# A change to a kernel

A Trainium2 kernel in Tile for eight cores. Each change is traced through the code before it is run; then its result is given, and at the end why.

## The inputs

From the reference program:

~~~python
kernel_name = 'mk_sandwich_d1_jaxref_r8_547120'
~~~

The reference program's inputs, by name, type and shape, before any split over the cores:

~~~text
L0_attn_hidden_states: bfloat16 [1, 1024, 512]
L0_attn_in_proj_w: bfloat16 [18560, 512]
L0_attn_conv_w: bfloat16 [10240, 1, 4]
L0_attn_conv_b: bfloat16 [10240]
L0_attn_dt_bias: bfloat16 [128]
L0_attn_A_log: bfloat16 [128]
L0_attn_D: bfloat16 [128]
L0_attn_norm_w: bfloat16 [8192]
L0_attn_out_proj_w: bfloat16 [512, 8192]
L0_ffn_w_gate: bfloat16 [1376, 512]
L0_ffn_w_up: bfloat16 [1376, 512]
L0_ffn_w_down: bfloat16 [512, 1376]
~~~

## The kernel

This version passes the check below.

~~~python
import numpy as np
import ml_dtypes
import concourse.tile as tile
import concourse.bass as bass
from concourse import mybir
BF = mybir.dt.bfloat16
F32 = mybir.dt.float32
AF = mybir.ActivationFunctionType
OP = mybir.AluOpType
ALL = [list(range(8))]
PSUM = bass.MemoryType.PSUM
EIGHT = ("core_a", "core_b", "hbm")
NC = 8
H = 16
EPS = 1e-5
MAGIC = 12582912.0
NI = 11
NDIAG = (2, 1)
EARLY = [0, 1, 2, 3, 4]
CT_ = 0.5 - 2.0 ** -17
def input_shard_spec():
    return {
        "L0_attn_dt_bias": (EIGHT,),
        "L0_attn_A_log": (EIGHT,),
        "L0_attn_D": (EIGHT,),
        "L0_attn_norm_w": (EIGHT,),
        "L0_attn_out_proj_w": (None, EIGHT),
        "L0_ffn_w_gate": (EIGHT, None),
        "L0_ffn_w_up": (EIGHT, None),
        "L0_ffn_w_down": (EIGHT, None),
    }
def _consts():
    ident = np.eye(128, dtype=np.float32)
    sel = np.zeros((128, 240), np.float32)
    for p in range(128):
        sel[p, 112 + p % 16] = 1.0
    mov = np.zeros((128, 4, 128), np.float32)
    vb = np.zeros((128, 4, 32), np.float32)
    for j in range(4):
        for s in range(3):
            vb[:, j, 12 + s] = 1.0
            for h in range(4):
                mov[32 * j + 4 * s + h, h, :] = 1.0
    pen_s = np.zeros((4, 32, 128), np.float32)
    pen_m = np.zeros((4, 32, 4, 128), np.float32)
    for b in range(32):
        for i in range(4):
            pen_s[:, b, 4 * b + i] = 2.0 ** (36 * i)
            if i < 3:
                pen_m[:, b, :, 4 * b + i] = -(2.0 ** (14 - 36 * (i + 1)))
        pen_m[:, b, :, 0:4 * b] = -(2.0 ** 17)
    cat = np.concatenate([ident, sel, pen_m.reshape(128, 512), vb.reshape(128, 128), pen_s.reshape(128, 128),
                          mov.reshape(128, 512)], axis=1)
    tri = np.triu(np.ones((128, 128), np.float32))
    return cat.astype(ml_dtypes.bfloat16), np.concatenate([tri, np.ones((128, 128), np.float32)], axis=1)
def kernel(tc, ins, outs):
    nc = tc.nc
    v, sc, gp, pe, sy = nc.vector, nc.scalar, nc.gpsimd, nc.tensor, nc.sync
    x_d = ins["L0_attn_hidden_states"]
    w_d = ins["L0_attn_in_proj_w"]
    cw_d = ins["L0_attn_conv_w"]
    cb_d = ins["L0_attn_conv_b"]
    out_d = outs[0]
    cbf, cf32 = _consts()
    cbf_d = nc.inline_tensor(cbf, name="cst_bf")
    cf_d = nc.inline_tensor(cf32, name="cst_f32")
    from contextlib import ExitStack
    with ExitStack() as es:
        P1 = es.enter_context(tc.tile_pool(name="one", bufs=1))
        PW = es.enter_context(tc.tile_pool(name="work", bufs=2))
        PX = es.enter_context(tc.tile_pool(name="px", bufs=5))
        PLm = es.enter_context(tc.tile_pool(name="plm", bufs=8))
        PM = es.enter_context(tc.tile_pool(name="pm", bufs=8, space=PSUM))
        ph1 = ExitStack()
        PB = ph1.enter_context(tc.tile_pool(name="ph1", bufs=1))
        PC = ph1.enter_context(tc.tile_pool(name="cacc", bufs=8))
        def mt():
            return PM.tile([128, 512], F32, name="m", tag="m")
        def tt():
            return mt()[:].bitcast(BF)
        pid = sy.partition_id()
        ET = mybir.EngineType
        ms = ExitStack()
        ms.enter_context(tc.manual_schedule())
        xo = PW.tile([128, 512], BF, name="xo", tag="z")
        sy.dma_start(out=xo[:], in_=x_d[0, bass.ds(pid * 128, 128), :])
        cst = P1.tile([128, 1136], BF, name="cst")
        sc.dma_start(out=cst[:], in_=cbf_d[:, 0:1136])
        ident = cst[:, 0:128]
        sel = cst[:, 128:368]
        pen_m = cst[:, 368:880]
        vbc = cst[:, 880:1008]
        pen_s = cst[:, 1008:1136]
        sm = P1.tile([128, 3, 16], BF, name="sm")
        for i, n in enumerate(("dt_bias", "A_log", "D")):
            sc.dma_start(out=sm[:, i, :], in_=ins["L0_attn_" + n][:].unsqueeze(0).to_broadcast([128, 16]))
        apid = sc.partition_id()
        cwb = PB.tile([128, 10, 4], BF, name="cwb")
        cbb = PB.tile([128, 10], BF, name="cbb")
        for (j0, n, r0) in ((8, 1, apid * 128 + 8192), (9, 1, apid * 128 + 9216), (0, 8, apid * 1024)):
            sc.dma_start(out=cwb[:, j0:j0 + n, :], in_=cw_d[bass.ds(r0, 128 * n), :, :].rearrange("(t p) o k -> p t (o k)", p=128))
            sc.dma_start(out=cbb[:, j0:j0 + n], in_=cb_d[bass.ds(r0, 128 * n)].rearrange("(t p) -> p t", p=128))
        cf = P1.tile([128, 256], F32, name="cf")
        sc.dma_start(out=cf[:], in_=cf_d[:, :])
        tri, ones = cf[:, 0:128], cf[:, 128:256]
        natw = P1.tile([128, 18, 512], BF, name="natw", tag="WgT")
        slot = [0]
        def load_w(row0, n):
            t = natw[:, slot[0]:slot[0] + 2, :]
            slot[0] += 2
            sy.dma_start(out=t[:, 0:n, :], in_=w_d[bass.ds(row0, 128 * n), :].rearrange("(t p) d -> p t d", p=128))
            return t
        nat = {}
        nat["bc"] = natw[:, 16:18, :]
        sy.dma_start(out=nat["bc"][:, 0, :], in_=w_d[bass.ds(pid * 128 + 16384, 128), :])
        sy.dma_start(out=nat["bc"][:, 1, :], in_=w_d[bass.ds(pid * 128 + 17408, 128), :])
        ndt = PW.tile([16, 512], BF, name="ndt", tag="xw")
        sy.dma_start(out=ndt[:], in_=w_d[bass.ds(pid * 16 + 18432, 16), :])
        nat["x0"] = load_w(pid * 1024 + 8192, 2)
        for i in range(1, 4):
            nat["x%d" % i] = load_w(pid * 1024 + 8192 + 256 * i, 2)
        for i in range(4):
            nat["g%d" % i] = load_w(pid * 1024 + 256 * i, 2)
        nwb = PB.tile([128, 8], BF, name="nwb")
        sc.dma_start(out=nwb[:], in_=ins["L0_attn_norm_w"][:].rearrange("(t p) -> p t", p=128))
        def stats(src, n, nm):
            st = PW.tile([128, v.BN_STATS_DIM], F32, name="st" + nm, tag="st")
            mv = PW.tile([128, v.BN_AGGR_DIM], F32, name="mv" + nm, tag="mv")
            v.bn_stats(st[0:n, :], src)
            v.bn_aggr(mv[0:n, :], st[0:n, :])
            return mv
        mhalf = P1.tile([128, 1], F32, name="mhalf")
        v.memset(mhalf[:], -0.5)
        oneb = P1.tile([128, 1], BF, name="oneb")
        v.memset(oneb[:], 1.0)
        def rstd(out, var):
            v.tensor_scalar(out, var, EPS, None, OP.add)
            return gp.tensor_tensor(out, out, mhalf[0:out.shape[0], :], OP.pow)
        mv = stats(xo[:], 128, "a")
        rs = PW.tile([128, 1], F32, name="rs", tag="rs")
        first_pow = rstd(rs[:], mv[:, 1:2])
        ho = PW.tile([128, 512], BF, name="ho", tag="z")
        first_ho = v.tensor_scalar(ho[:], xo[:], mv[:, 0:1], rs[:], OP.subtract, OP.mult)
        pt = tt()
        for k in range(4):
            pe.transpose(pt[:, 128 * k:128 * k + 128], ho[:, 128 * k:128 * k + 128], ident)
        hTm = PW.tile([128, 512], BF, name="hTm", tag="xw")
        first_hTm = v.tensor_copy(hTm[:], pt[:, 0:512])
        hT = PB.tile([128, 8, 512], BF, name="hT")
        with tc.collective(replica_groups=ALL, shared_outs=[hT[:]], sems=1) as cc:
            inc = cc.remote_dma_broadcast_einops(hT[:], hTm[:], remote_sem=cc.sems[0], repeat="R p f -> S p R f")
            cc.wait_inc(cc.sems[0], inc, acquire=[hT[:]])
        hTv = hT[:].rearrange("p r (k t) -> p r k t", k=4)
        cw = P1.tile([128, 10, 4], F32, name="cw")
        cb = P1.tile([128, 10], F32, name="cb")
        nw = P1.tile([128, 8], F32, name="nw")
        smf = P1.tile([128, 3, 16], F32, name="smf")
        DI = P1.tile([128, 16, 128], BF, name="DI")
        vbig = PB.tile([128, 8, 128], BF, name="vbig", tag="dg")
        Dl = P1.tile([128, 16], BF, name="Dl")
        sc.copy(smf[:], sm[:])
        gp.tensor_copy(vbig[:], vbc.unsqueeze(1).to_broadcast([128, 8, 128]))
        WT = PB.tile([128, 18, 4, 128], BF, name="WT")
        def wtrans(src, j, n, eng):
            p = tt()
            for t in range(n):
                for k in range(4):
                    pe.transpose(p[:, (t * 4 + k) * 128:(t * 4 + k + 1) * 128], src[:, t, 128 * k:128 * k + 128], ident)
            dst = WT[:, j:j + n, :, :].rearrange("p a k c -> p (a k c)")
            if eng:
                sc.copy(dst, p[:, 0:n * 512])
            else:
                v.tensor_copy(dst, p[:, 0:n * 512])
        def wx(i, eng):
            wtrans(nat["x%d" % i], 2 * i, 2, eng)
        def wg(i, eng):
            wtrans(nat["g%d" % i], 10 + 2 * i, 2, eng)
        xpre = PB.tile([128, 10, 516], BF, name="xpre")
        halo = PB.tile([128, 10, 3], BF, name="halo")
        v.memset(xpre[:, :, 0:3], 0.0)
        BT = PB.tile([128, 512], BF, name="BT")
        CT = P1.tile([128, 1024], BF, name="CT")
        Btok = P1.tile([128, 8, 128], BF, name="Btok")
        xtok = {}
        Gm = P1.tile([128, 8, 128], BF, name="Gm")
        acc = {}
        def proj(j, hf):
            ps = mt()
            for k in range(4):
                pe.matmul(ps[:], WT[:, j, k, :], hTv[:, 4 * hf:4 * hf + 4, k, :], start=(k == 0), stop=(k == 3))
            return ps
        def UP(j, hf):
            ps = proj(j, hf)
            sc.copy(xpre[:, j, 3:515], ps[:])
        def UC(j, hf, part=(0, 4)):
            k0 = 0 if j >= 8 else NDIAG[hf]
            if part[0] == 0:
                if j >= 8:
                    acc[j, hf] = BT[:] if j == 8 else CT[:, 512 * hf:512 * hf + 512]
                else:
                    acc[j, hf] = PC.tile([128, 512], BF, name="ca", tag="ca")[:]
            a = acc[j, hf]
            for k in range(max(k0, part[0]), part[1]):
                if k == k0:
                    v.tensor_scalar(a, xpre[:, j, k:k + 512], cw[:, j, k:k + 1], cb[:, j:j + 1], OP.mult, OP.add)
                else:
                    v.scalar_tensor_tensor(a, xpre[:, j, k:k + 512], cw[:, j, k:k + 1], a, OP.mult, OP.add)
        WdtT = PB.tile([128, 4, 16], BF, name="WdtT")
        p = tt()
        for k in range(4):
            pe.transpose(p[:, 16 * k:16 * k + 16], ndt[:, 128 * k:128 * k + 128], ident[0:16, 0:16])
        v.tensor_copy(WdtT[:].rearrange("p k c -> p (k c)"), p[:, 0:64])
        wtrans(nat["bc"], 8, 2, 0)
        wx(0, 0)
        Aneg = P1.tile([128, 16], F32, name="Aneg")
        sc.activation(Aneg[:], smf[:, 1, :], AF.Exp)
        v.tensor_scalar(Aneg[:], Aneg[:], -1.0, None, OP.mult)
        wx(1, 1)
        sc.copy(cw[:], cwb[:])
        sc.copy(cb[:], cbb[:])
        pd = mt()
        for c in range(NC):
            for k in range(4):
                pe.matmul(pd[:, 16 * c:16 * c + 16], hTv[:, c, k, :], WdtT[:, k, :], start=(k == 0), stop=(k == 3))
        def small(nm):
            return (P1 if nm in ("dec", "wdt") else PB).tile([128, 128], F32, name=nm)
        def c8(t):
            return t[:].rearrange("p (c h) -> p c h", c=8)
        dtr, dta, dtv, adt = small("dtr"), small("dta"), small("dtv"), small("adt")
        acs, tot, dec, wdt, vv = (small(n) for n in ("acs", "tot", "dec", "wdt", "vv"))
        v.tensor_tensor(c8(dtr), pd[:, 0:128].rearrange("p (c h) -> p c h", c=8),
                        smf[:, 0, :].unsqueeze(1).to_broadcast([128, 8, 16]), OP.add)
        v.tensor_copy(Dl[:], smf[:, 2, :])
        UP(8, 0)
        sc.activation(dta[:], dtr[:], AF.Abs)
        sc.activation(dta[:], dta[:], AF.Exp, scale=-1.0)
        UP(9, 0)
        wx(2, 0)
        UC(8, 0, (0, 2))
        sc.activation(dta[:], dta[:], AF.Ln, bias=1.0)
        v.scalar_tensor_tensor(dtv[:], dtr[:], 0.0, dta[:], OP.max, OP.add)
        v.tensor_tensor(c8(adt), c8(dtv), Aneg[:].unsqueeze(1).to_broadcast([128, 8, 16]), OP.mult)
        v.tensor_scalar(vv[:], dtv[:], 1e-30, None, OP.max)
        UP(0, 0)
        pa = mt()
        pe.matmul(pa[:, 0:128], tri, adt[:], start=True, stop=True)
        pe.matmul(pa[:, 128:256], ones, adt[:], start=True, stop=True)
        sc.activation(vv[:], vv[:], AF.Ln)
        UC(8, 0, (2, 4))
        UP(1, 0)
        wx(3, 1)
        UP(2, 0)
        stat = PB.tile([128, 8, 128], BF, name="stat")
        acs3 = PB.tile([128, 3, 128], BF, name="acs3")
        mov = P1.tile([128, 8, 512], BF, name="mov", tag="gate1")
        for j in range(4):
            sy.dma_start(out=mov[32 * j:32 * j + 12, :, :],
                         in_=cbf_d[32 * j:32 * j + 12, 1136:1648].unsqueeze(1).to_broadcast([12, 8, 512]))
        def split(src, put):
            cur = src
            for s in range(3):
                put(s, cur)
                if s < 2:
                    nb = PW.tile([128, 128], BF, name="nb", tag="nb")
                    nr = PW.tile([128, 128], F32, name="nr", tag="nr")
                    v.tensor_copy(nb[:], cur[:])
                    v.tensor_tensor(nr[:], cur[:], nb[:], OP.subtract)
                    cur = nr
        def put_v(s, cur):
            v.tensor_copy(vbig[:].rearrange("p c (j r) -> p c j r", j=4)[:, :, :, 4 * s:4 * s + 4],
                          cur[:].rearrange("p (c j h) -> p c j h", c=8, j=4))
        def put_a(s, cur):
            v.tensor_copy(acs3[:, s, :].rearrange("p (j c h) -> p c j h", c=8, j=4),
                          cur[:].rearrange("p (c j h) -> p c j h", c=8, j=4))
        v.tensor_copy(acs[:], pa[:, 0:128])
        split(acs, put_a)
        UP(3, 0)
        p = tt()
        for s in range(3):
            pe.transpose(p[:, 128 * s:128 * s + 128], acs3[:, s, :], ident)
        aT = PB.tile([128, 3, 128], BF, name="aT")
        v.tensor_tensor(vv[:], vv[:], acs[:], OP.subtract)
        v.tensor_copy(aT[:].rearrange("p s l -> p (s l)"), p[:, 0:384])
        aD = nc.dram_tensor("aD", [128, 3, 128], BF)
        sy.dma_start(out=aD[:, :, :], in_=aT[:])
        for j in range(4):
            sy.dma_start(out=mov[32 * j + 12:32 * j + 15, :, :].rearrange("s c (h l) -> s (c h) l", h=4),
                         in_=aD[32 * j:32 * j + 32, :, :].rearrange("a s l -> s a l"))
        v.tensor_copy(tot[:], pa[:, 128:256])
        split(vv, put_v)
        v.tensor_tensor(wdt[:], tot[:], acs[:], OP.subtract)
        ub = PB.tile([128, 128], BF, name="ub")
        sc.activation(ub[:], acs[:], AF.Exp)
        sc.activation(dec[:], tot[:], AF.Exp)
        sc.activation(wdt[:], wdt[:], AF.Exp)
        UP(4, 0)
        UC(9, 0)
        p = tt()
        for c in range(NC):
            pe.transpose(p[:, 128 * c:128 * c + 128], vbig[:, c, :], ident)
        v.tensor_copy(stat[:].rearrange("p c s -> p (c s)"), p[:])
        p = tt()
        pe.transpose(p[:, 0:128], ub[:], ident)
        uT = PB.tile([128, 128], BF, name="uT")
        v.tensor_copy(uT[:], p[:, 0:128])
        v.tensor_tensor(wdt[:], wdt[:], dtv[:], OP.mult)
        uD = nc.dram_tensor("uD", [128, 128], BF)
        sy.dma_start(out=uD[:, :], in_=uT[:])
        UP(5, 0)
        UC(0, 0)
        UP(6, 0)
        UC(1, 0)
        Ls = {}
        lastf = [None, None, None]
        def act(out, src, f):
            if lastf[0] != f:
                lastf[0], lastf[2] = f, lastf[1]
            if lastf[2] is None:
                lastf[1] = sc.activation(out, src, f)
            else:
                with tc.issue_after(lastf[2].ins):
                    lastf[1] = sc.activation(out, src, f)
        def decay(c):
            es_ = [mt() for _ in range(4)]
            Ls[c] = PLm.tile([128, 16, 128], BF, name="L", tag="L")
            for j, e in enumerate(es_):
                q = slice(32 * j, 32 * j + 32)
                pe.matmul(e[:], pen_s[q, :], pen_m[q, :], start=True, stop=False, tile_position=(32 * j, 0))
            for j, e in enumerate(es_):
                pe.matmul(e[:], stat[32 * j:32 * j + 15, c, :], mov[32 * j:32 * j + 15, c, :],
                          start=False, stop=True, tile_position=(32 * j, 0))
            for j, e in enumerate(es_):
                act(Ls[c][:, 4 * j:4 * j + 4, :].rearrange("p h l -> p (h l)"), e[:], AF.Exp)
        gp.tensor_tensor(DI[:], ident.unsqueeze(1).to_broadcast([128, 16, 128]),
                         Dl[:].unsqueeze(2).to_broadcast([128, 16, 128]), OP.mult)
        mx = max(NDIAG)
        dg = PB.tile([128, 8, mx, 128], BF, name="dg", tag="dg")
        for j in range(8):
            for k in range(mx):
                gp.tensor_scalar(dg[:, j, k, :], ident, cw[:, j, k:k + 1], None, OP.mult)
        def silu(out, src):
            return act(out, src, AF.Silu)
        def BC(hf):
            o = 512 * hf
            silu(BT[:], BT[:])
            silu(CT[:, o:o + 512], CT[:, o:o + 512])
            p = tt()
            for c in range(4):
                pe.transpose(p[:, 128 * c:128 * c + 128], BT[:, 128 * c:128 * c + 128], ident)
            v.tensor_copy(Btok[:, 4 * hf:4 * hf + 4, :].rearrange("p c s -> p (c s)"), p[:, 0:512])
            pg = mt()
            for c in range(4):
                q = o + 128 * c
                pe.matmul(pg[:, 128 * c:128 * c + 128], BT[:, 128 * c:128 * c + 128], CT[:, q:q + 128], start=True, stop=True)
            v.tensor_copy(Gm[:, 4 * hf:4 * hf + 4, :].rearrange("p c s -> p (c s)"), pg[:])
        def XT(c):
            hf, o = c // 4, 128 * (c % 4)
            nd = NDIAG[hf]
            xtok[c] = PX.tile([128, 1024], BF, name="xt", tag="xt")
            for g in range(2):
                ps = mt()
                for jj in range(4):
                    j = 4 * g + jj
                    q = slice(128 * jj, 128 * jj + 128)
                    pe.matmul(ps[:, q], acc[j, hf][:, 128 * (c % 4):128 * (c % 4) + 128], ident, start=True, stop=(nd == 0))
                    for k in range(nd):
                        pe.matmul(ps[:, q], xpre[:, j, o + k:o + k + 128], dg[:, j, k, :], start=False, stop=(k == nd - 1))
                silu(xtok[c][:, 512 * g:512 * g + 512], ps[:])
        gates = [None, None]
        def GT(j, hf):
            if gates[hf] is None:
                gates[hf] = P1.tile([128, 8, 512], BF, name="gate%d" % hf, tag="gate%d" % hf)
            ps = proj(10 + j, hf)
            silu(gates[hf][:, j, :], ps[:])
        WoT = P1.tile([128, 8, 512], BF, name="WoT")
        won = []
        wonb = P1.tile([128, 8, 512], BF, name="wonb", tag="gate0")
        def WOL():
            for i in range(4):
                won.append(wonb[:, 2 * i:2 * i + 2, :])
                sy.dma_start(out=won[i].rearrange("p a b -> p (a b)"), in_=ins["L0_attn_out_proj_w"][128 * i:128 * i + 128, :])
        def WO(jj):
            p = tt()
            for a in range(2):
                j = 2 * jj + a
                for i in range(4):
                    pe.transpose(p[:, (4 * a + i) * 128:(4 * a + i + 1) * 128],
                                 won[i].rearrange("p a b -> p (a b)")[:, 128 * j:128 * j + 128], ident)
            for a in range(2):
                j = 2 * jj + a
                v.tensor_scalar(WoT[:, j, :], p[:, 512 * a:512 * a + 512], nw[:, j:j + 1], None, OP.mult)
        recv = [P1.tile([128, 514], BF, name="recv%d" % c) for c in range(NC)]
        cus, states, zs, sqs = {}, {}, {}, {}
        def h64(ap):
            return ap.rearrange("p (h e) -> p h e", e=64)
        def CL(c):
            cus[c] = PW.tile([128, 16, 128], BF, name="cu", tag="cu")
            sy.dma_start(out=cus[c][:].rearrange("p h l -> p (h l)"),
                         in_=uD[16 * c:16 * c + 16, :].rearrange("h l -> (h l)").unsqueeze(0).to_broadcast([128, 2048]))
        def MC(c):
            M = Ls[c]
            v.tensor_tensor(M[:], M[:], Gm[:, c, :].unsqueeze(1).to_broadcast([128, 16, 128]), OP.mult)
            if c > 0:
                cu = cus[c]
                v.tensor_tensor(cu[:], cu[:], CT[:, 128 * c:128 * c + 128].unsqueeze(1).to_broadcast([128, 16, 128]), OP.mult)
        def ST(c):
            if c >= NC - 1:
                return
            xw = PW.tile([128, 1024], BF, name="xw", tag="xw")
            gp.tensor_tensor(h64(xw[:]), h64(xtok[c][:]),
                             wdt[:, 16 * c:16 * c + 16].unsqueeze(2).to_broadcast([128, 16, 64]), OP.mult)
            new = PW.tile([128, 1024], BF, name="state", tag="state")
            if c > 0:
                sd = P1.tile([128, 1024], BF, name="sd", tag="sd")
                gp.tensor_tensor(h64(sd[:]), h64(states[c - 1][:]),
                                 dec[:, 16 * c:16 * c + 16].unsqueeze(2).to_broadcast([128, 16, 64]), OP.mult)
            for g in range(2):
                s5 = slice(512 * g, 512 * g + 512)
                pS = mt()
                pe.matmul(pS[:], Btok[:, c, :], xw[:, s5], start=True, stop=True)
                if c > 0:
                    v.tensor_tensor(new[:, s5], pS[:], sd[:, s5], OP.add)
                else:
                    v.tensor_copy(new[:, s5], pS[:])
            states[c] = new
        def Y(c):
            hf, cq = c // 4, c % 4
            M = Ls[c]
            z = PW.tile([128, 8, 128], BF, name="z", tag="z")
            sq = P1.tile([128, 8, 128], BF, name="sq", tag="sq")
            zs[c], sqs[c] = z, sq
            for g in range(2):
                py = mt()
                for jj in range(4):
                    for b in range(2):
                        h = 8 * g + 2 * jj + b
                        o = py[64 * b:64 * b + 64, 128 * jj:128 * jj + 128]
                        xh = xtok[c][:, 64 * h:64 * h + 64]
                        pe.matmul(o, xh, M[:, h, :], start=True, stop=False)
                        pe.matmul(o, xh, DI[:, h, :], start=False, stop=(c == 0))
                        if c > 0:
                            pe.matmul(o, states[c - 1][:, 64 * h:64 * h + 64], cus[c][:, h, :], start=False, stop=True)
                v.tensor_tensor(z[:, 4 * g:4 * g + 4, :], py[:].rearrange("p (j l) -> p j l", j=4),
                                gates[hf][:, 4 * g:4 * g + 4, 128 * cq:128 * cq + 128], OP.mult)
                sc.activation(sq[:, 4 * g:4 * g + 4, :].rearrange("p j l -> p (j l)"), py[:], AF.Square)
        def OPJ(c):
            z, sq = zs[c], sqs[c]
            ob, os = mt(), mt()
            for j in range(8):
                pe.matmul(ob[:], z[:, j, :], WoT[:, j, :], start=(j == 0), stop=(j == 7))
            for j in range(8):
                pe.matmul(os[:, 0:1], sq[:, j, :], oneb[:], start=(j == 0), stop=(j == 7))
            snd = PW.tile([128, 514], BF, name="snd", tag="snd")
            sc.copy(snd[:, 0:512], ob[:])
            v.tensor_copy(snd[:, 512:513], os[:, 0:1])
            v.tensor_tensor(snd[:, 513:514], os[:, 0:1], snd[:, 512:513], OP.subtract)
            with tc.collective(replica_groups=ALL, shared_outs=[recv[c][:]], sems=1) as cc:
                inc = cc.remote_dma_broadcast_einops(recv[c][:], snd[:], remote_sem=cc.sems[0],
                                                     rearrange="R (S t) e -> S (R t) e")
                cc.wait_inc(cc.sems[0], inc, acquire=[recv[c][:]])
        WgT = P1.tile([128, 8, 8, 172], BF, name="WgT", tag="WgT")
        WdT = P1.tile([128, NI, 8, 64], BF, name="WdT")
        WgTf = WgT[:].rearrange("p a r c -> p a (r c)")
        n1, n2 = [], []
        def FWL():
            for nm in ("L0_ffn_w_gate", "L0_ffn_w_up"):
                t = PW.tile([128, 2, 512], BF, name="n1", tag="cu")
                sy.dma_start(out=t[:, 0, :], in_=ins[nm][0:128, :])
                sy.dma_start(out=t[0:44, 1, :], in_=ins[nm][128:172, :])
                n1.append(t)
            t = PW.tile([64, 1376], BF, name="n2", tag="state")
            sy.dma_start(out=t[:], in_=ins["L0_ffn_w_down"][:, :])
            n2.append(t)
        wgs = [P1.tile([128, 4, 172], BF, name="wgs%d" % a, tag=("sd", "sq")[a]) for a in range(2)]
        wds = PW.tile([128, NI, 64], BF, name="wds", tag="z")
        def FW(a):
            p = tt()
            if a < 2:
                for k in range(4):
                    pe.transpose(p[:, 172 * k:172 * k + 128], n1[a][:, 0, 128 * k:128 * k + 128], ident)
                    pe.transpose(p[:, 172 * k + 128:172 * k + 172], n1[a][0:44, 1, 128 * k:128 * k + 128], ident[0:44, 0:44])
                v.tensor_copy(wgs[a][:].rearrange("p k c -> p (k c)"), p[:, 0:688])
            else:
                v.memset(wds[96:128, 10, :], 0.0)
                for i in range(NI):
                    w = 128 if i < 10 else 96
                    src = n2[0][:, 128 * i:128 * i + w]
                    pe.transpose(p[0:w, 64 * i:64 * i + 64], src, ident[0:64, 0:64])
                v.tensor_copy(wds[:, 0:10, :].rearrange("p i c -> p (i c)"), p[:, 0:640])
                v.tensor_copy(wds[0:96, 10, :], p[0:96, 640:704])
        def FWX():
            with tc.collective(replica_groups=ALL, shared_outs=[WgT[:], WdT[:]], sems=3) as cc:
                for i, (o, w) in enumerate(((WgT[:, 0:4, :, :], wgs[0]), (WgT[:, 4:8, :, :], wgs[1]), (WdT[:], wds))):
                    n = cc.remote_dma_broadcast_einops(o, w[:], remote_sem=cc.sems[i], repeat="R p a c -> S p a R c")
                    cc.wait_inc(cc.sems[i], n, acquire=[o])
        def halo_out():
            gp.tensor_copy(halo[:], xpre[:, :, 512:515])
            gp.tensor_copy(xpre[:, :, 0:3], halo[:])
        WOL()
        FWL()
        wg(0, 0)
        UC(2, 0)
        decay(0)
        UP(7, 0)
        wg(1, 0)
        UC(3, 0)
        wg(2, 0)
        decay(1)
        UC(4, 0)
        wg(3, 0)
        UC(5, 0)
        sc.copy(nw[:], nwb[:])
        decay(2)
        UC(6, 0)
        decay(3)
        UC(7, 0)
        ms.close()
        FW(0)
        FW(1)
        FW(2)
        FWX()
        WO(0)
        WO(1)
        WO(2)
        WO(3)
        CL(1)
        CL(2)
        BC(0)
        GT(0, 0)
        XT(0)
        MC(0)
        ST(0)
        GT(1, 0)
        XT(1)
        GT(2, 0)
        XT(2)
        MC(1)
        ST(1)
        GT(3, 0)
        XT(3)
        halo_out()
        GT(4, 0)
        GT(5, 0)
        UP(8, 1)
        GT(6, 0)
        UP(9, 1)
        GT(7, 0)
        for c in range(4, 8):
            decay(c)
        Y(0)
        UC(8, 1)
        UP(0, 1)
        UC(9, 1)
        UP(1, 1)
        OPJ(0)
        MC(2)
        ST(2)
        UC(0, 1)
        UP(2, 1)
        Y(1)
        CL(3)
        UC(1, 1)
        UP(3, 1)
        OPJ(1)
        MC(3)
        ST(3)
        UC(2, 1)
        UP(4, 1)
        Y(2)
        CL(4)
        UC(3, 1)
        UP(5, 1)
        OPJ(2)
        UP(6, 1)
        UC(4, 1)
        UP(7, 1)
        Y(3)
        CL(5)
        OPJ(3)
        UC(5, 1)
        UC(6, 1)
        UC(7, 1)
        BC(1)
        XT(4)
        GT(0, 1)
        MC(4)
        ST(4)
        GT(1, 1)
        XT(5)
        GT(2, 1)
        MC(5)
        GT(3, 1)
        ST(5)
        GT(4, 1)
        GT(5, 1)
        XT(6)
        GT(6, 1)
        GT(7, 1)
        Y(4)
        CL(6)
        XT(7)
        MC(6)
        ST(6)
        OPJ(4)
        ph1.close()
        PL = es.enter_context(tc.tile_pool(name="tail", bufs=1, reuse_waits="tile"))
        PL2 = es.enter_context(tc.tile_pool(name="tail2", bufs=2, reuse_waits="tile"))
        LATE = [c for c in range(NC) if c not in EARLY]
        xr = PL.tile([128, 2, 512], BF, name="xr")
        NE = len(EARLY)
        for c in range(NC):
            i, r = (0, 16 * c) if c < NE else (1, 16 * (c - NE))
            sy.dma_start(out=xr[r:r + 16, i, :], in_=x_d[0, bass.ds(pid * 16 + 128 * c, 16), :])
        Y(5)
        CL(7)
        OPJ(5)
        MC(7)
        T = {}
        def TA(cs, xres, nm):
            n = 16 * len(cs)
            po = mt()
            pq = mt()
            for i, c in enumerate(cs):
                st = sel[:, 112 - 16 * i:112 - 16 * i + n]
                pe.matmul(po[0:n, :], st, recv[c][:, 0:512], start=(i == 0), stop=(i == len(cs) - 1))
            for i, c in enumerate(cs):
                st = sel[:, 112 - 16 * i:112 - 16 * i + n]
                pe.matmul(pq[0:n, 0:2], st, recv[c][:, 512:514], start=(i == 0), stop=(i == len(cs) - 1))
            mv = stats(po[0:n, :], n, "o" + nm)
            f = PL.tile([128, 1], F32, name="f" + nm)
            q = PL.tile([128, 2], F32, name="q" + nm)
            v.tensor_scalar(q[0:n, :], pq[0:n, 0:2], EPS / 8192.0, EPS * EPS / 2.0, OP.mult, OP.add)
            v.scalar_tensor_tensor(f[0:n, :], q[0:n, 0:1], q[0:n, 1:2], mv[0:n, 1:2], OP.add, OP.add)
            gp.tensor_tensor(f[0:n, :], f[0:n, :], mhalf[0:n, :], OP.pow)
            x1 = PL.tile([128, 512], F32, name="x1" + nm)
            v.tensor_scalar(x1[0:n, :], po[0:n, :], mv[0:n, 0:1], f[0:n, :], OP.subtract, OP.mult)
            v.tensor_tensor(x1[0:n, :], x1[0:n, :], xres, OP.add)
            mv2 = stats(x1[0:n, :], n, "p" + nm)
            r2 = PL.tile([128, 1], F32, name="r2" + nm)
            rstd(r2[0:n, :], mv2[0:n, 1:2])
            h2 = PL.tile([128, 512], BF, name="h2" + nm)
            v.tensor_scalar(h2[0:n, :], x1[0:n, :], mv2[0:n, 0:1], r2[0:n, :], OP.subtract, OP.mult)
            p = tt()
            for k in range(4):
                pe.transpose(p[:, n * k:n * k + n], h2[0:n, 128 * k:128 * k + 128], ident[0:n, 0:n])
            hT2 = PL.tile([128, 4, n], BF, name="hT2" + nm)
            v.tensor_copy(hT2[:].rearrange("p k t -> p (k t)"), p[:, 0:4 * n])
            T[nm] = (n, x1, hT2)
        def TB(nm):
            n, x1, hT2 = T[nm]
            iq = PL.tile([128, NI, n], BF, name="iq" + nm)
            T[nm] = (n, x1, iq)
            per = 512 // n
            ng = -(-NI // per)
            per = -(-NI // ng)
            for i0 in range(0, NI, per):
                ni = min(per, NI - i0)
                pgt, put = mt(), mt()
                for (ps, a) in ((pgt, 0), (put, 4)):
                    for i in range(ni):
                        w = 128 if i0 + i < 10 else 96
                        for k in range(4):
                            pe.matmul(ps[0:w, n * i:n * i + n], WgTf[:, a + k, 128 * (i0 + i):128 * (i0 + i) + w],
                                      hT2[:, k, :], start=(k == 0), stop=(k == 3))
                spans = [(0, ni, 128)] if i0 + ni < NI else [(0, ni - 1, 128), (ni - 1, ni, 96)]
                sgt = PL2.tile([128, 512], F32, name="sg" + nm, tag="sg")
                clt = PL2.tile([128, 512], F32, name="cl" + nm, tag="cl")
                for (b, e, w) in spans:
                    cs_ = slice(b * n, e * n)
                    sg, cl = sgt[0:w, cs_], clt[0:w, cs_]
                    sc.activation(sg, pgt[0:w, cs_], AF.Silu, scale=1.0 / 128.0)
                    v.tensor_tensor(sg, sg, put[0:w, cs_], OP.mult)
                    v.tensor_scalar(cl, sg, -CT_, CT_, OP.max, OP.min)
                    v.tensor_tensor(sg, sg, cl, OP.subtract)
                    v.tensor_scalar(sg, sg, 127.0, -128.0, OP.min, OP.max)
                    v.tensor_scalar(iq[0:w, i0 + b:i0 + e, :].rearrange("p i t -> p (i t)"), sg, MAGIC, -MAGIC, OP.add, OP.add)
        def TC(cs, nm):
            n, x1, iq = T[nm]
            pdn = mt()
            for i in range(NI):
                w = 128 if i < 10 else 96
                pe.matmul(pdn[0:n, :], iq[0:w, i, :], WdT[0:w, i, :, :].rearrange("p r c -> p (r c)"),
                          start=(i == 0), stop=(i == NI - 1))
            dn = PL.tile([128, 512], F32, name="dn" + nm)
            cl = PL2.tile([128, 512], F32, name="cl" + nm, tag="cl")
            v.tensor_scalar(cl[0:n, :], pdn[0:n, :], -CT_ / 128.0, CT_ / 128.0, OP.max, OP.min)
            v.tensor_tensor(dn[0:n, :], pdn[0:n, :], cl[0:n, :], OP.subtract)
            v.tensor_scalar(dn[0:n, :], dn[0:n, :], 128.0, 127.0, OP.mult, OP.min)
            v.tensor_scalar(dn[0:n, :], dn[0:n, :], -128.0, MAGIC, OP.max, OP.add)
            v.tensor_scalar(dn[0:n, :], dn[0:n, :], -MAGIC, None, OP.add)
            mv3 = stats(dn[0:n, :], n, "d" + nm)
            r3 = PL.tile([128, 1], F32, name="r3" + nm)
            rstd(r3[0:n, :], mv3[0:n, 1:2])
            v.tensor_scalar(dn[0:n, :], dn[0:n, :], mv3[0:n, 0:1], r3[0:n, :], OP.subtract, OP.mult)
            yo = PL.tile([n, 512], BF, name="yo" + nm)
            v.tensor_tensor(yo[:], dn[0:n, :], x1[0:n, :], OP.add)
            fin = PL.tile([n, 8, 512], BF, name="fin" + nm, tag="fin")
            with tc.collective(replica_groups=ALL, shared_outs=[fin[:]], sems=1) as cc:
                inc = cc.remote_dma_broadcast_einops(fin[:], yo[:], remote_sem=cc.sems[0], repeat="R p f -> S p R f")
                cc.wait_inc(cc.sems[0], inc, acquire=[fin[:]])
            for i, c in enumerate(cs):
                sy.dma_start(out=out_d[0, 128 * c:128 * c + 128, :].rearrange("(r t) d -> t r d", r=8),
                             in_=fin[16 * i:16 * i + 16, :, :])
        TA(EARLY, xr[0:16 * NE, 0, :], "e")
        Y(6)
        OPJ(6)
        TB("e")
        Y(7)
        OPJ(7)
        TC(EARLY, "e")
        TA(LATE, xr[0:128 - 16 * NE, 1, :], "l")
        TB("l")
        TC(LATE, "l")
~~~

## The check

Each version is built for the chip and then run in the instruction-level simulator with its race detector on. The run must end, and the outputs must be finite and agree with the reference within bounds. A version can fail by a data race, a semaphore race, a deadlock, NaN or inf, wrong values, a read of memory that it has not written, or a refusal by the build. The simulator fills memory that was never written with NaN and refuses most reads of bytes that still belong to an earlier tile. Tile gives a tile its slot at its first write; tiles of one tag take their slots in the order in which the code first writes them, while other ready work may be reordered; a deadlock over slots is found when the kernel is built.

## Change 1, to the kernel above

~~~diff
--- before.py
+++ after.py
@@ -403,23 +403,23 @@
             if c > 0:
                 cu = cus[c]
                 v.tensor_tensor(cu[:], cu[:], CT[:, 128 * c:128 * c + 128].unsqueeze(1).to_broadcast([128, 16, 128]), OP.mult)
-        def ST(c):
-            if c >= NC - 1:
-                return
-            xw = PW.tile([128, 1024], BF, name="xw", tag="xw")
-            gp.tensor_tensor(h64(xw[:]), h64(xtok[c][:]),
+        xws, sds = {}, {}
+        def SA(c):
+            xws[c] = PW.tile([128, 1024], BF, name="xw", tag="xw")
+            gp.tensor_tensor(h64(xws[c][:]), h64(xtok[c][:]),
                              wdt[:, 16 * c:16 * c + 16].unsqueeze(2).to_broadcast([128, 16, 64]), OP.mult)
+        def SD(c):
+            sds[c] = P1.tile([128, 1024], BF, name="sd", tag="sd")
+            gp.tensor_tensor(h64(sds[c][:]), h64(states[c - 1][:]),
+                             dec[:, 16 * c:16 * c + 16].unsqueeze(2).to_broadcast([128, 16, 64]), OP.mult)
+        def SB(c):
             new = PW.tile([128, 1024], BF, name="state", tag="state")
-            if c > 0:
-                sd = P1.tile([128, 1024], BF, name="sd", tag="sd")
-                gp.tensor_tensor(h64(sd[:]), h64(states[c - 1][:]),
-                                 dec[:, 16 * c:16 * c + 16].unsqueeze(2).to_broadcast([128, 16, 64]), OP.mult)
             for g in range(2):
                 s5 = slice(512 * g, 512 * g + 512)
                 pS = mt()
-                pe.matmul(pS[:], Btok[:, c, :], xw[:, s5], start=True, stop=True)
+                pe.matmul(pS[:], Btok[:, c, :], xws[c][:, s5], start=True, stop=True)
                 if c > 0:
-                    v.tensor_tensor(new[:, s5], pS[:], sd[:, s5], OP.add)
+                    v.tensor_tensor(new[:, s5], pS[:], sds[c][:, s5], OP.add)
                 else:
                     v.tensor_copy(new[:, s5], pS[:])
             states[c] = new
@@ -515,57 +515,67 @@
         decay(3)
         UC(7, 0)
         ms.close()
+        es.enter_context(tc.manual_schedule(engines={ET.Pool, ET.SP}))
         FW(0)
         FW(1)
         FW(2)
-        FWX()
-        WO(0)
-        WO(1)
-        WO(2)
-        WO(3)
         CL(1)
         CL(2)
         BC(0)
+        XT(0)
+        SA(0)
+        FWX()
+        MC(0)
         GT(0, 0)
-        XT(0)
-        MC(0)
-        ST(0)
+        XT(1)
+        SA(1)
         GT(1, 0)
-        XT(1)
+        SB(0)
+        SD(1)
+        XT(2)
+        SA(2)
         GT(2, 0)
-        XT(2)
         MC(1)
-        ST(1)
-        GT(3, 0)
         XT(3)
         halo_out()
+        UP(8, 1)
+        SB(1)
+        UP(9, 1)
+        GT(3, 0)
         GT(4, 0)
         GT(5, 0)
-        UP(8, 1)
+        UC(8, 1)
         GT(6, 0)
-        UP(9, 1)
+        UC(9, 1)
         GT(7, 0)
-        for c in range(4, 8):
-            decay(c)
+        WO(0)
+        WO(1)
         Y(0)
-        UC(8, 1)
+        SD(2)
+        SB(2)
+        SA(3)
+        WO(2)
+        WO(3)
+        decay(4)
+        MC(2)
+        OPJ(0)
         UP(0, 1)
-        UC(9, 1)
+        UC(0, 1)
         UP(1, 1)
-        OPJ(0)
-        MC(2)
-        ST(2)
-        UC(0, 1)
-        UP(2, 1)
+        decay(5)
         Y(1)
         CL(3)
+        SD(3)
+        SB(3)
         UC(1, 1)
+        UP(2, 1)
+        OPJ(1)
+        decay(6)
+        MC(3)
+        UC(2, 1)
         UP(3, 1)
-        OPJ(1)
-        MC(3)
-        ST(3)
-        UC(2, 1)
         UP(4, 1)
+        decay(7)
         Y(2)
         CL(4)
         UC(3, 1)
@@ -574,34 +584,43 @@
         UP(6, 1)
         UC(4, 1)
         UP(7, 1)
+        UC(5, 1)
+        BC(1)
+        GT(0, 1)
         Y(3)
         CL(5)
-        OPJ(3)
-        UC(5, 1)
+        GT(1, 1)
         UC(6, 1)
         UC(7, 1)
-        BC(1)
+        OPJ(3)
         XT(4)
-        GT(0, 1)
+        SA(4)
+        SD(4)
         MC(4)
-        ST(4)
-        GT(1, 1)
+        GT(2, 1)
         XT(5)
-        GT(2, 1)
-        MC(5)
+        SA(5)
         GT(3, 1)
-        ST(5)
+        SB(4)
         GT(4, 1)
         GT(5, 1)
-        XT(6)
+        SD(5)
         GT(6, 1)
         GT(7, 1)
         Y(4)
         CL(6)
+        XT(6)
+        SB(5)
+        SA(6)
+        SD(6)
+        MC(5)
+        OPJ(4)
         XT(7)
+        Y(5)
+        CL(7)
+        SB(6)
         MC(6)
-        ST(6)
-        OPJ(4)
+        OPJ(5)
         ph1.close()
         PL = es.enter_context(tc.tile_pool(name="tail", bufs=1, reuse_waits="tile"))
         PL2 = es.enter_context(tc.tile_pool(name="tail2", bufs=2, reuse_waits="tile"))
@@ -611,10 +630,6 @@
         for c in range(NC):
             i, r = (0, 16 * c) if c < NE else (1, 16 * (c - NE))
             sy.dma_start(out=xr[r:r + 16, i, :], in_=x_d[0, bass.ds(pid * 16 + 128 * c, 16), :])
-        Y(5)
-        CL(7)
-        OPJ(5)
-        MC(7)
         T = {}
         def TA(cs, xres, nm):
             n = 16 * len(cs)
@@ -701,12 +716,13 @@
             for i, c in enumerate(cs):
                 sy.dma_start(out=out_d[0, 128 * c:128 * c + 128, :].rearrange("(r t) d -> t r d", r=8),
                              in_=fin[16 * i:16 * i + 16, :, :])
+        Y(6)
+        MC(7)
         TA(EARLY, xr[0:16 * NE, 0, :], "e")
-        Y(6)
         OPJ(6)
-        TB("e")
         Y(7)
         OPJ(7)
+        TB("e")
         TC(EARLY, "e")
         TA(LATE, xr[0:128 - 16 * NE, 1, :], "l")
         TB("l")
~~~

### Trace

**Step 1. The diff, in order.**
- Hunk 1 splits `ST` into `SA` (tag `xw`, 2 slots), `SD` (tag `sd`, 1 slot) and `SB` (tag `state`, 2 slots, two PSUM tiles of tag `m`). The dicts `xws` and `sds` are new; the guard `c >= NC - 1` goes.
- Hunk 2 adds `manual_schedule(engines={ET.Pool, ET.SP})` and reorders the first half. `FWX` moves behind `SA(0)`, the four `WO` calls move behind `GT(7, 0)`, `decay(4..7)` are spread out, and `UC(8,1)`/`UC(9,1)` come earlier. Tags touched, among others: `m`, `gate0`, `gate1`, `sd`, `sq`, `L`, `ca`, `BT`.
- Hunk 3 reorders the second half (`BC(1)`, `GT(j,1)`, `XT(4..7)`, `Y(3..5)`) and puts `Y(5)`, `CL(7)`, `OPJ(5)` before `ph1.close()`.
- Hunk 4 removes those calls from their place after the close.
- Hunk 5 moves `Y(6)` before `TA(EARLY)`, puts `MC(7)` behind `Y(6)`, and moves `TB("e")` after `OPJ(7)`.

**Step 2. The split of ST: names and operands.** `SB(c)` reads `xws[c]` for c = 0..6. The `SA` calls are 0, 1, 2, 3, 4, 5, 6, each ahead of its `SB`. `SB(c)` reads `sds[c]` for c > 0, and `SD(1)` to `SD(6)` each precede their `SB`. `SD(c)` reads `states[c-1]`: `SB(0)` precedes `SD(1)`, `SB(1)` precedes `SD(2)`, and so on to `SB(5)` before `SD(6)`. No `SB(7)` is called, so the lost guard matters nowhere. The GpSimd operands are all SBUF tiles, which agrees with the rule that GpSimd cannot reach PSUM; `pS` is read by VectorE.

**Step 3. Slots of `xw`, `sd`, `state`.** `xw` holds two. `xws[2]` takes the slot of `xws[0]`, whose reader `SB(0)` comes before `SA(2)`; `xws[3]` needs `SB(1)`, also earlier; `xws[6]` needs `SB(4)`, earlier. `sd` has one slot: `wgs[0]` is read in `FWX`, ahead of `SD(1)`; `SD(2)` follows `SB(1)`; `SD(6)` follows `SB(5)`. `state` goes n2, s0, s1, s2. Here s2 needs the slot of s0, and `Y(1)`, written after `SB(2)`, still reads `states[0]`. Does that close a cycle? `SB(2)` would hold at most two PSUM tiles while `Y(1)` runs, and `Y(1)` needs nothing from s2. `SA(3)`, next on the ordered Pool queue, needs only `xtok[3]` and the slot of `xws[1]`. That place alone gives no cycle.

**Step 4. Moving `WO`: who owns tag `gate0`?** The tag has two tiles in pool `P1`, which has `bufs=1`:
`wonb = P1.tile([128, 8, 512], BF, name="wonb", tag="gate0")`
`gates[hf] = P1.tile([128, 8, 512], BF, name="gate%d" % hf, tag="gate%d" % hf)`.
With hf = 0 both name `gate0`, so one slot serves both. `wonb` is first written by the DMAs in `WOL()`, called before `ms.close()`. It is read through `won[i]` by the transposes in `WO(0)` to `WO(3)`. The slot is free only after its last accessor, thus after all four `WO` calls.

Before the change, `WO(0)` to `WO(3)` stood ahead of `GT(0, 0)`. Now `GT(0, 0)` comes first, and its `silu(gates[hf][:, j, :], ps[:])` is the first write of `gates[0]`. That write must wait for reads written much later.

**Step 5. Can `WO` be pulled ahead, as other ready work may be?** TensorE is outside the set `{ET.Pool, ET.SP}`, so reordering there is allowed. Yet `WO` starts with `p = tt()`, which is `mt()`, tag `m` of `PM` with `bufs=8`. Tiles of one tag are first written in code order, so the tile of `WO(0)` comes after every earlier `m` tile. The question becomes how many of those earlier tiles can be stuck.

Each `GT(j, 0)` does `ps = proj(10 + j, hf)`, takes one `m` tile, and frees it only after its silu into `gates[0]`. By hand, from `MC(0)` on:
- `GT(0,0)`: its tile is filled, silu blocked. Held 1.
- `XT(1)`: two tiles, silu to `xtok`, freed. `GT(1,0)`: held 2.
- `SB(0)`, `XT(2)`: freed. `GT(2,0)`: held 3.
- `XT(3)`, `UP(8,1)`, `SB(1)`, `UP(9,1)`: freed, given five free slots. `GT(3,0)`: held 4.
- `GT(4,0)`, `GT(5,0)`: held 6.
- `GT(6,0)`: held 7. `GT(7,0)`: held 8.
- `WO(0)`: wants a ninth tile. None is free.

All eight 2 KiB banks hold gate projections whose only reader is a silu waiting for `gate0`. `gate0` waits for `WO(0..3)`, and `WO(0)` waits for a bank. This is a closed cycle.

**Step 6. Any escape?** Could a blocked silu write before `wonb` is released? All eight write the same tile `gates[0]`, which has no slot, so none can. Could `gates[0]` take other space? `P1` is built with `bufs=1`, and `gate1` is a separate tag holding `mov`, still needed by `decay(4)` to `decay(7)`. Could the `m` tile of `WO(0)` be first written ahead of the tile of `GT(7,0)`? The order within a tag forbids it. If ScalarE were issued strictly in code order, the block would come even earlier, at `GT(0,0)`. Besides, `WO(2)` and `WO(3)` stand after `Y(0)`, whose `v.tensor_tensor(z[...], py[...], gates[hf][...])` needs `gates[0]`; its PSUM tiles add two more that could never drain. The cycle holds on every schedule.

**Step 7. Remaining places.**
- `gate1`: `decay(7)` is written before `GT(0, 1)`, so `mov` has its last reads before `gates[1]` is written.
- `sq`: `wgs[1]` is read in `FWX`, before `Y(0)` writes `sq`.
- `cu`: `CL(3)` follows `Y(1)`, `CL(4)` follows `Y(2)`, `CL(7)` follows `Y(5)`; each follows the last reader of its slot, so the ordered SP queue is not caught.
- `xt`, five slots: `XT(5)` needs `Y(0)`, `XT(6)` needs `Y(1)`, `XT(7)` needs `Y(2)`, all earlier.
- `BT`: `UC(8,1)` overwrites it after the reads of `BC(0)`; `BC(1)` follows `UC(8,1)` and `UC(9,1)`.
- `halo_out` follows `XT(3)`, whose matmuls read `xpre`, and precedes `UP(8,1)`.
- `WoT` is complete after `WO(3)`, ahead of `OPJ(0)`.

**Step 8. Weighing.** The split of `ST` and the other reorderings close. The move of `WO` behind eight `GT(j, 0)` calls does not: the single `gate0` slot and the eight `m` banks wait on each other whatever the order chosen among ready work. No data can be wrong first, since slot allocation itself cannot proceed. The forecast is a deadlock over slots, reported while the kernel is built.

Verdict before the run: it deadlocks (chance of passing: 4 in 100).

### Result

The version deadlocked.

~~~text
concourse.bass_interp.DeadlockException: Deadlock detected!
Tile cu_1128 (needed by I-1129, InstDMACopy from kernel.py::398) is waiting for a slot of tag 'cu' (without tag= or offset=, a tile's tag is its name) of pool 'work' (bufs=2); all of that tag's slots are held by cu_661, cu_663.
Tile gate0_719 (needed by I-725, InstActivation from kernel.py::322) is waiting for a slot of tag 'gate0' (without tag= or offset=, a tile's tag is its name) of pool 'one' (bufs=1); all of that tag's slots are held by wonb_464.
Tile m_899 (needed by I-900, InstMatmult from kernel.py::387) is waiting for a slot of tag 'm' (without tag= or offset=, a tile's tag is its name) of pool 'pm' (bufs=8); all of that tag's slots are held by m_720, m_757, m_803, m_861, m_867, m_873, m_883, m_893.
If the tiles on a line above must be live at the same time, raise bufs= for their tag or give some of them another tag.
Core 0, ins I-901, InstMatmult from kernel.py::387 deadlocked waiting for instruction I-900, InstMatmult from kernel.py::387 to start in instruction I-901
Core 0, ins I-902, InstMatmult from kernel.py::387 deadlocked waiting for instruction I-900, InstMatmult from kernel.py::387 to start in instruction I-902
Core 0, ins I-904, InstMatmult from kernel.py::387 deadlocked waiting for instruction I-900, InstMatmult from kernels/tile_own_9
~~~

## Trying a fix

Steps 4 and 5 found this fault: gate0_719 waits for wonb_464, m_899 (I-900, line 387) is the tile of WO(0), and the eight holders m_720 to m_893 are the GT(j, 0) projections. cu_1128 fits CL(3), behind Y(1), a consequence. All WO calls must precede GT(0, 0).

~~~diff
--- before.py
+++ after.py
@@ -527,4 +527,8 @@
         FWX()
         MC(0)
+        WO(0)
+        WO(1)
+        WO(2)
+        WO(3)
         GT(0, 0)
         XT(1)
@@ -549,12 +553,8 @@
         UC(9, 1)
         GT(7, 0)
-        WO(0)
-        WO(1)
         Y(0)
         SD(2)
         SB(2)
         SA(3)
-        WO(2)
-        WO(3)
         decay(4)
         MC(2)
~~~

All reads of wonb now precede the first write of gates[0], so each GT(j, 0) tile can drain. No tile or byte is added. The main risk is a second cycle with Pool and SP in code order: SB(2) and SB(3) each hold up to two m tiles until Y(1) and Y(2) free their state slots, leaving six banks for work that needs neither. The other slots of cu, xw, sd, xt and ca have earlier last readers, so a pass is likely. Chance of passing: 84 in 100.

The patched version passed the check.

The pass confirms that the order closes and the outputs agree, in the build and the simulator; the patched version was not run on a chip. The patch cures the fault and gives up the late `WO` placement. "All WO calls must precede GT(0, 0)" is too strong: by the code, reordering lets them drain behind a few `GT` calls while banks stay free. The two hunks were tested only together.

## Why change 1 failed

The tag `gate0` has one slot, which a tile keeps until its last accessor, and first writes within a tag keep code order. A blocked writer alone is survivable where other ready work may pass it, as on ScalarE here: the cycle closes when blocked writers use up the tag that the freeing reader needs. In the first kernel all `WO` calls stood ahead of `GT(0, 0)`.

The build stops while the instructions are being ordered, so no program exists and nothing reaches a chip.

The trace in hindsight. Steps 4 and 5 decided it, and both hold. The patched version keeps `SB(2)` ahead of `Y(1)`, the order examined in step 3 and named as the main risk of the fix, so its pass settles that point for the build and the simulator. The first kernel already wrote `ST(2)` ahead of `Y(1)`, though without the fixed order of Pool and SP at that place.

To carry over. When a change moves the readers of a one-slot tile behind the first write of another tile with the same tag, count the slots of each other tag, PSUM tiles included, that the blocked writers and the work waiting on them hold before each moved reader takes its own. On an engine whose order is fixed, one blocked writer ahead of such a reader is enough.
